# A change to a kernel

A Trainium2 kernel in Tile for eight cores. Each change is traced through the code before it is run; then its result is given, and at the end why.

## The inputs

From the reference program:

~~~python
kernel_name = 'mk_seq_preln_d1_jaxref_r4_0d9228'
~~~

The reference program's inputs, by name, type and shape, before any split over the cores:

~~~text
L0_attn_x: bfloat16 [2, 2048, 256]
L0_attn_Wq: bfloat16 [256, 256]
L0_attn_bq: bfloat16 [256]
L0_attn_Wk: bfloat16 [256, 256]
L0_attn_bk: bfloat16 [256]
L0_attn_Wv: bfloat16 [256, 256]
L0_attn_bv: bfloat16 [256]
L0_attn_Wo: bfloat16 [256, 256]
L0_attn_bo: bfloat16 [256]
L0_attn_nrope_freq: bfloat16 [1]
L0_ffn_gate_w: bfloat16 [8, 256]
L0_ffn_w_up: bfloat16 [8, 768, 256]
L0_ffn_w_down: bfloat16 [8, 256, 384]
L0_ffn_sg_gate: bfloat16 [384, 256]
L0_ffn_sg_up: bfloat16 [384, 256]
L0_ffn_sg_down: bfloat16 [256, 384]
~~~

## The kernel

This version passes the check below.

~~~python
import math
import numpy as np
from concourse import mybir
from concourse.libnrt import (
    PhysicalAddress,
    get_dma_mask_from_physical,
    logical_to_physical_core_id,
)
import concourse.bass as bass
BF = mybir.dt.bfloat16
F32 = mybir.dt.float32
U32 = mybir.dt.uint32
AF = mybir.ActivationFunctionType
ALU = mybir.AluOpType
ET = mybir.EngineType
ALL8 = ("core_a", "core_b", "hbm")
GROUPS = [list(range(8))]
EPS = 1e-5
PI_LO = 3.1415925
def input_shard_spec():
    return {
        "L0_attn_x": ("core_a", ("core_b", "hbm"), None),
        "L0_ffn_w_up": (ALL8, None, None),
        "L0_ffn_w_down": (ALL8, None, None),
    }
def rank_address(arm, rank):
    logical = arm.logical - arm.logical % 8 + rank
    phys = logical_to_physical_core_id(logical, arm.node_id_4, trn_type="TRN2")
    return PhysicalAddress.from_phys(phys, node_id=arm.node_id_4)
def send_to(cc, arm, rank, out_ap, in_ap, sem):
    pa = rank_address(arm, rank)
    mask = get_dma_mask_from_physical(arm.pa.phys, pa.phys)
    cc.remote_dma(
        out_ap,
        in_ap,
        remote_sem=sem,
        pid=pa.pnc,
        routing_id=pa.rid,
        dma_engine_mask=mask,
    )
def arrivals_at(arm, rank, senders):
    me = rank_address(arm, rank)
    return sum(bin(get_dma_mask_from_physical(rank_address(arm, r).phys, me.phys)).count("1") for r in senders)
def kernel(tc, ins, outs):
    nc = tc.nc
    x_d = ins["L0_attn_x"]
    out = outs[0]
    part = np.arange(128)
    d = part % 64
    spatial = d >= 32
    j = (d - 32) % 16
    cols = np.zeros((128, 4), np.float32)
    cols[:, 0] = np.where(spatial, -j / 16.0, 0.0)
    cols[:, 1] = np.where(spatial, 2.0 * math.pi / 2047.0 * (1 - 3e-7), 0.0)
    cols[:, 2] = np.where(d < 48, 1.0, -1.0)
    cols[:, 3] = -math.pi / 2
    cols_d = nc.inline_tensor(cols, name="rope_cols")
    off_d = nc.inline_tensor(
        np.repeat(np.arange(4, dtype=np.float32)[:, None] * 512, 128, 1), name="rope_off")
    ident_d = nc.inline_tensor(np.eye(128).astype(mybir.dt.np(BF)), name="ident")
    with (
        tc.sbuf_pool(name="const", bufs=1) as cp,
        tc.sbuf_pool(name="work", bufs=1) as wp,
        tc.psum_pool(name="ps", bufs=1) as pp,
        tc.manual_schedule(engines={ET.PE, ET.Activation, ET.DVE}),
    ):
        def big(name, dt=F32):
            w = 512 if dt == F32 else 1024
            return pp.tile([128, 2, w], dt, name=name, tag="sc", bufs=3)
        def acc_tile(name, dt=F32):
            return pp.tile([128, 512 if dt == F32 else 1024], dt, name=name, tag="acc", bufs=2)
        x_sb = cp.tile([128, 4, 256], BF, name="x_sb")
        xr = x_d[0].rearrange("(a p) e -> p a e", p=128)
        freq = cp.tile([128, 1], BF, name="freq")
        rcol = cp.tile([128, 4], F32, name="rcol")
        ident = cp.tile([128, 128], BF, name="ident_b")
        wqk = cp.tile([128, 2, 2, 256], BF, name="wqk")
        wv = cp.tile([128, 2, 256], BF, name="wv")
        wo = cp.tile([128, 2, 256], BF, name="wo")
        brow = cp.tile([1, 2, 256], BF, name="brow")
        bvc = cp.tile([128, 2], BF, name="bvc")
        bob = cp.tile([128, 256], BF, name="bob")
        gate = cp.tile([8, 256], BF, name="gate")
        raw_up = cp.tile([128, 2, 6, 256], BF, name="raw_up")
        raw_dn = cp.tile([128, 2, 2, 384], BF, name="raw_dn")
        offc = cp.tile([128, 1], F32, name="offc")
        nc.sync.dma_start(out=x_sb[:, 0:2], in_=xr[:, 0:2])
        nc.scalar.dma_start(out=freq[:], in_=ins["L0_attn_nrope_freq"][None, :].to_broadcast([128, 1]))
        nc.sync.dma_start(out=x_sb[:, 2:4], in_=xr[:, 2:4])
        nc.scalar.dma_start(out=rcol[:], in_=cols_d[:, :])
        nc.scalar.dma_start(out=ident[:], in_=ident_d[:, :])
        def load_row(i, n):
            nc.sync.dma_start(out=brow[:, i], in_=ins[n][None, :])
        def load_kp(t, n):
            nc.sync.dma_start(out=t, in_=ins[n][:, :].rearrange("(k p) e -> p k e", p=128))
        load_kp(wqk[:, 0], "L0_attn_Wk")
        load_kp(wqk[:, 1], "L0_attn_Wq")
        load_row(0, "L0_attn_bk")
        load_row(1, "L0_attn_bq")
        load_kp(wv[:], "L0_attn_Wv")
        nc.sync.dma_start(out=raw_up[:, 0], in_=ins["L0_ffn_w_up"][0].rearrange("(f p) e -> p f e", p=128))
        nc.sync.dma_start(out=raw_dn[:, 0], in_=ins["L0_ffn_w_down"][0].rearrange("(k p) f -> p k f", p=128))
        nc.sync.dma_start(out=bvc[:], in_=ins["L0_attn_bv"][:].rearrange("(k p) -> p k", p=128))
        nc.sync.dma_start(out=raw_up[:, 1, 0:3], in_=ins["L0_ffn_sg_gate"][:, :].rearrange("(f p) e -> p f e", p=128))
        nc.sync.dma_start(out=raw_up[:, 1, 3:6], in_=ins["L0_ffn_sg_up"][:, :].rearrange("(f p) e -> p f e", p=128))
        nc.sync.dma_start(out=raw_dn[:, 1], in_=ins["L0_ffn_sg_down"][:, :].rearrange("(k p) f -> p k f", p=128))
        load_kp(wo[:], "L0_attn_Wo")
        nc.sync.dma_start(out=bob[:], in_=ins["L0_attn_bo"][None, :].to_broadcast([128, 256]))
        nc.sync.dma_start(out=gate[:], in_=ins["L0_ffn_gate_w"][:, :])
        ones = cp.tile([128, 512], BF, name="ones")
        nc.vector.memset(ones[:], 1.0)
        def warm(n):
            wt = acc_tile("warm")
            for _ in range(n):
                nc.tensor.matmul(wt[:], ones[:, 0:128], ones[:], start=True, stop=True)
        warm(11)
        nc.scalar.preload_act_table(AF.Silu)
        th = cp.tile([128, 1], F32, name="th")
        nc.scalar.activation(th[:], freq[:], AF.Tanh, scale=0.5)
        mhalf = cp.tile([128, 2], F32, name="mhalf")
        pos = cp.tile([128, 512], F32, name="pos")
        iota8 = cp.tile([128, 8], F32, name="iota8")
        def rstd_of(var_ap, n, name):
            ve = wp.tile([128, n], F32, name=name + "_ve", bufs=2)
            nc.vector.tensor_scalar(ve[:], var_ap, EPS, None, ALU.add)
            r = wp.tile([128, n], F32, name=name + "_r", bufs=2)
            nc.gpsimd.tensor_tensor(r[:], ve[:], mhalf[:, 0:n], ALU.pow)
            return r
        wsw = cp.tile([128, 2, 2, 256], BF, name="wsw")
        def swap_cols(src, dst, eng):
            s = src.rearrange("p (g t c) -> p g t c", t=2, c=16)
            t = dst.rearrange("p (g t c) -> p g t c", t=2, c=16)
            eng(t[:, :, 0], s[:, :, 1])
            eng(t[:, :, 1], s[:, :, 0])
        mv = cp.tile([128, 4, 2], F32, name="mv")
        xn = cp.tile([128, 4, 256], BF, name="xn")
        xnT = cp.tile([128, 2, 512], BF, name="xnT")
        u = cp.tile([128, 512], F32, name="u")
        ua = cp.tile([128, 512], F32, name="ua")
        sin_t = cp.tile([128, 512], BF, name="sin_t")
        cos_t = cp.tile([128, 512], BF, name="cos_t")
        swap_cols(wqk[:, 0].rearrange("p k e -> p (k e)"), wsw[:, 0].rearrange("p k e -> p (k e)"), nc.scalar.copy)
        rs = []
        bsw = cp.tile([1, 2, 256], BF, name="bsw")
        base = cp.tile([128, 1], F32, name="base")
        invf = cp.tile([128, 1], F32, name="invf")
        invs = cp.tile([128, 1], F32, name="invs")
        uoff = cp.tile([128, 1], F32, name="uoff")
        with tc.manual_schedule(engines={ET.Pool}):
            nc.gpsimd.memset(mhalf[:], -0.5)
            pid = nc.gpsimd.partition_id()
            nc.gpsimd.dma_start(out=offc[:], in_=off_d[bass.ds(pid % 4, 1), :].rearrange("a p -> p a"))
            nc.gpsimd.iota(pos[:], pattern=[[1, 512]], base=0, channel_multiplier=0, allow_small_or_imprecise_dtypes=True)
            for hh in range(2):
                sts = []
                for t in (hh * 2, hh * 2 + 1):
                    st = wp.tile([128, 6], F32, name="st", bufs=4)
                    nc.vector.bn_stats(st[:], x_sb[:, t])
                    sts.append(st)
                for t in (hh * 2, hh * 2 + 1):
                    nc.vector.bn_aggr(mv[:, t], sts[t % 2][:])
                rs.append(rstd_of(mv[:, hh * 2:hh * 2 + 2, 1], 2, "ln1"))
                if hh == 0:
                    nc.vector.tensor_scalar(base[:], th[:], 1700.0, 10000.0, ALU.mult, ALU.add)
                    nc.gpsimd.tensor_tensor(invf[:], base[:], rcol[:, 0:1], ALU.pow)
            nc.gpsimd.iota(iota8[:], pattern=[[1, 8]], base=0, channel_multiplier=0, allow_small_or_imprecise_dtypes=True)
            swap_cols(wqk[:, 1].rearrange("p k e -> p (k e)"), wsw[:, 1].rearrange("p k e -> p (k e)"), nc.gpsimd.tensor_copy)
            swap_cols(brow[:, 0:2].rearrange("p a e -> p (a e)"), bsw[:].rearrange("p a e -> p (a e)"), nc.gpsimd.tensor_copy)
        bcol = cp.tile([128, 8], F32, name="bcol")
        def bias_columns():
            bps = acc_tile("bps")
            for i in range(2):
                for m in range(2):
                    c = (i * 2 + m) * 2
                    nc.tensor.matmul(bps[:, c:c + 1], brow[:, i, m * 128:(m + 1) * 128], ones[0:1, 0:1], start=True, stop=True)
                    nc.tensor.matmul(bps[:, c + 1:c + 2], bsw[:, i, m * 128:(m + 1) * 128], ones[0:1, 0:1], start=True, stop=True)
            nc.vector.tensor_copy(bcol[:], bps[:, 0:8])
        def hs(hh):
            return slice(hh * 256, hh * 256 + 256)
        def transpose_half(hh):
            r1 = rs[hh]
            tp = acc_tile("tp", BF)
            for q in range(2):
                t = hh * 2 + q
                nc.vector.tensor_scalar(xn[:, t], x_sb[:, t], mv[:, t, 0:1], r1[:, q:q + 1], ALU.subtract, ALU.mult)
                for k in range(2):
                    nc.tensor.transpose(tp[:, k * 256 + q * 128:k * 256 + (q + 1) * 128], xn[:, t, k * 128:(k + 1) * 128], ident[:])
            return tp
        def evac_half(hh, tp):
            nc.scalar.copy(xnT[:, :, hs(hh)], tp[:, 0:512].rearrange("p (k q) -> p k q", k=2))
        def cos_half(hh):
            nc.scalar.activation(cos_t[:, hs(hh)], ua[:, hs(hh)], AF.Sin, bias=rcol[:, 3:4])
        def abs_half(hh):
            nc.vector.scalar_tensor_tensor(ua[:, hs(hh)], u[:, hs(hh)], -1.0, u[:, hs(hh)], ALU.mult, ALU.max)
        kT_t = [cp.tile([128, 1024], BF, name=f"kT{s}") for s in range(4)]
        vv_t = [cp.tile([128, 1040], BF, name=f"vv{s}") for s in range(4)]
        kT = [t[:].rearrange("p (m t) -> p m t", m=2) for t in kT_t]
        vv = [t[:].rearrange("p (c h e) -> p c h e", c=4, h=4) for t in vv_t]
        qT = cp.tile([128, 2, 512], BF, name="qT")
        nc.gpsimd.memset(vv[0][:, :, :, 64:65], 1.0)
        def project(i, m, hh, ps):
            for v, w in enumerate((wqk, wsw)):
                for k in range(2):
                    nc.tensor.matmul(ps[:, v * 256:(v + 1) * 256], w[:, i, k, m * 128:(m + 1) * 128], xnT[:, k, hs(hh)], start=(k == 0), stop=(k == 1))
            return ps
        def rope(ps, i, m, hh, dst, add=nc.vector):
            c = (i * 2 + m) * 2
            ta = wp.tile([128, 256], BF, name="ta", bufs=4)
            tb = wp.tile([128, 256], BF, name="tb", bufs=4)
            nc.vector.scalar_tensor_tensor(ta[:], ps[:, 0:256], bcol[:, c:c + 1], cos_t[:, hs(hh)], ALU.add, ALU.mult)
            nc.vector.scalar_tensor_tensor(tb[:], ps[:, 256:512], bcol[:, c + 1:c + 2], sin_t[:, hs(hh)], ALU.add, ALU.mult)
            add.tensor_tensor(dst[:, hs(hh)], ta[:], tb[:], ALU.add)
        def bank(name):
            return big(name)[:, 0]
        tp0 = transpose_half(0)
        nc.vector.tensor_tensor(invs[:], invf[:], rcol[:, 1:2], ALU.mult)
        nc.vector.tensor_scalar(uoff[:], offc[:], invs[:], -PI_LO, ALU.mult, ALU.add)
        nc.vector.tensor_scalar(u[:], pos[:], invs[:], uoff[:], ALU.mult, ALU.add)
        evac_half(0, tp0)
        nc.scalar.activation(sin_t[:], u[:], AF.Sin, scale=rcol[:, 2:3])
        abs_half(0)
        cos_half(0)
        tp1 = transpose_half(1)
        bias_columns()
        abs_half(1)
        pk00 = project(0, 0, 0, bank("pk00"))
        pq00 = project(1, 0, 0, bank("pq00"))
        evac_half(1, tp1)
        cos_half(1)
        nc.scalar.preload_act_table(AF.Exp)
        rope(pk00, 0, 0, 0, kT[0][:, 0])
        rope(pq00, 1, 0, 0, qT[:, 0])
        pk01 = project(0, 0, 1, bank("pk01"))
        rope(pk01, 0, 0, 1, kT[0][:, 0])
        pq01 = project(1, 0, 1, acc_tile("pq01"))
        rope(pq01, 1, 0, 1, qT[:, 0])
        pk1 = [project(0, 1, hh, acc_tile(f"pk1{hh}")) for hh in range(2)]
        for hh in range(2):
            rope(pk1[hh], 0, 1, hh, kT[0][:, 1], nc.gpsimd)
        def own_q1():
            pq1 = [project(1, 1, hh, acc_tile(f"pq1{hh}")) for hh in range(2)]
            for hh in range(2):
                rope(pq1[hh], 1, 1, hh, qT[:, 1])
        def own_v():
            for a in range(2):
                vps = acc_tile(f"vps{a}")
                for t in (a * 2, a * 2 + 1):
                    for k in range(2):
                        nc.tensor.matmul(vps[:, (t % 2) * 256:(t % 2 + 1) * 256], xnT[:, k, t * 128:(t + 1) * 128], wv[:, k], start=(k == 0), stop=(k == 1))
                nc.vector.tensor_copy(vv[0][:, a * 2:a * 2 + 2, :, 0:64], vps[:].rearrange("p (b h e) -> p b h e", b=2, h=4))
        def exchange(bufs, stream):
            with tc.collective(replica_groups=GROUPS, shared_outs=[bufs[s][:] for s in (1, 2, 3)], sems=3, stream=stream) as cc:
                for arm in tc.SwitchCoreId([ET.Pool], n=256):
                    r = arm.logical % 8
                    for s in (1, 2, 3):
                        send_to(cc, arm, r // 4 * 4 + (r - s) % 4, bufs[s][:], bufs[0][:], cc.sems[s - 1])
                for s in (1, 2, 3):
                    cc.wait_inc(cc.sems[s - 1], 16, acquire=[bufs[s][:]])
        wt_own = cp.tile([128, 2304], BF, name="wt_own")
        wt_sh = cp.tile([128, 2304], BF, name="wt_sh")
        wt_all = cp.tile([128, 8, 2304], BF, name="wt_all")
        def tr_up(which, dst, k):
            tp = acc_tile("tw", BF) if which == 0 else big("tw", BF)[:, 0]
            for f in range(6):
                nc.tensor.transpose(tp[:, f * 128:(f + 1) * 128], raw_up[:, which, f, k * 128:(k + 1) * 128], ident[:])
            nc.vector.tensor_copy(dst[:, k * 768:(k + 1) * 768], tp[:, 0:768])
        def tr_down(which, dst):
            tp = acc_tile("tw2", BF) if which == 0 else big("tw2", BF)[:, 0]
            for f in range(3):
                for k in range(2):
                    c = (f * 2 + k) * 128
                    nc.tensor.transpose(tp[:, c:c + 128], raw_dn[:, which, k, f * 128:(f + 1) * 128], ident[:])
            nc.vector.tensor_copy(dst[:, 1536:2304], tp[:, 0:768])
        def gather_weights():
            with tc.collective(replica_groups=GROUPS, shared_outs=[wt_all[:]], sems=1, stream="w") as cc:
                inc = cc.remote_dma_broadcast_einops(wt_all[:], wt_own[:], remote_sem=cc.sems[0], repeat="R p f -> S p R f")
                cc.wait_inc(cc.sems[0], inc, acquire=[wt_all[:]])
        gateT = cp.tile([128, 2, 8], BF, name="gateT")
        def tr_gate():
            gps = big("gps", BF)[:, 0]
            for k in range(2):
                nc.tensor.transpose(gps[:, k * 8:(k + 1) * 8], gate[:, k * 128:(k + 1) * 128], ident[0:8, 0:8])
            nc.vector.tensor_copy(gateT[:].rearrange("p k e -> p (k e)"), gps[:, 0:16])
        def scores(half, m, s, c2):
            sc = big("sc")
            for kc in range(2):
                for jj in range(2):
                    nc.tensor.matmul(
                        sc[:, jj, kc * 256:(kc + 1) * 256],
                        kT[s][jj * 64:(jj + 1) * 64, m, (c2 * 2 + kc) * 128:(c2 * 2 + kc + 1) * 128],
                        qT[jj * 64:(jj + 1) * 64, m, half * 256:(half + 1) * 256],
                        start=True, stop=True)
            return sc
        def exps(sc, s):
            if s == 0:
                p = wp.tile([128, 2, 512], BF, name="p0", bufs=8)
            else:
                p = wp.tile([128, 2, 512], BF, name="p", bufs=6)
            nc.scalar.activation(p[:], sc[:], AF.Exp, scale=0.125)
            return p
        def attn_av(acc, p, m, s, c2, first, last):
            for kc in range(2):
                for jj in range(2):
                    for qt in range(2):
                        f = first and kc == 0 and jj == 0 and qt == 0
                        nc.tensor.matmul(
                            acc[:, qt, jj],
                            p[:, jj, kc * 256 + qt * 128:kc * 256 + (qt + 1) * 128],
                            vv[s][:, c2 * 2 + kc, m * 2 + jj],
                            start=f, stop=(last and kc == 1), skip_group_check=True)
        ao = [cp.tile([128, 2, 4, 64], BF, name=f"ao{h}") for h in range(2)]
        lsum = [cp.tile([128, 2, 2, 2], F32, name=f"lsum{h}") for h in range(2)]
        xb = cp.tile([128, 4, 256], F32, name="xb")
        def residual():
            bw = big("bw")[:, 0]
            for k in range(2):
                nc.tensor.matmul(bw[:, 0:256], bvc[:, k:k + 1].to_broadcast([128, 128]), wo[:, k], start=(k == 0), stop=(k == 1))
            bsum = cp.tile([128, 256], F32, name="bsum")
            nc.vector.tensor_tensor(bsum[:], bw[:, 0:256], bob[:], ALU.add)
            for t in range(4):
                nc.gpsimd.tensor_tensor(xb[:, t], x_sb[:, t], bsum[:], ALU.add)
        def normalise(half, m, acc):
            nc.vector.tensor_copy(lsum[half][:, :, m], acc[:, :, :, 64])
            rl = wp.tile([128, 2, 2, 1], F32, name="rl", bufs=2)
            nc.vector.reciprocal(rl[:, :, :, 0], lsum[half][:, :, m])
            nc.vector.tensor_tensor(ao[half][:, :, m * 2:m * 2 + 2], acc[:, :, :, 0:64], rl[:].to_broadcast([128, 2, 2, 64]), ALU.mult)
        fins = {key: cp.tile([128, 8, w], BF, name=f"fin{key[0]}{key[1]}") for key, w in (((0, 0), 512), ((1, 0), 256), ((1, 1), 256))}
        def clear_fins():
            for f in fins.values():
                nc.gpsimd.memset(f[:, 1:8], 0.0)
        class Half:
            pass
        def chain(half):
            h = Half()
            def misc(name, dt=F32):
                if half == 0:
                    return big(name, dt)[:, 0]
                return acc_tile(name, dt)
            def stage_wo_t():
                tp = misc("tp2", BF)
                for k in range(2):
                    for qt in range(2):
                        nc.tensor.transpose(tp[:, k * 256 + qt * 128:k * 256 + (qt + 1) * 128], ao[half][:, qt, k * 2:k * 2 + 2].rearrange("p h e -> p (h e)"), ident[:])
                h.aoT = wp.tile([128, 2, 256], BF, name="aoT", bufs=2)
                nc.vector.tensor_copy(h.aoT[:].rearrange("p k q -> p (k q)"), tp[:, 0:512])
            def stage_wo():
                ps = misc("ops")
                for qt in range(2):
                    o = ps[:, qt * 256:(qt + 1) * 256]
                    for k in range(2):
                        nc.tensor.matmul(o, h.aoT[:, k, qt * 128:(qt + 1) * 128], wo[:, k], start=(k == 0), stop=(k == 1))
                h.x2 = wp.tile([128, 2, 256], F32, name="x2", bufs=2)
                mv2 = wp.tile([128, 2, 2], F32, name="mv2", bufs=2)
                nc.vector.tensor_tensor(h.x2[:].rearrange("p a b -> p (a b)"), ps[:], xb[:, half * 2:half * 2 + 2].rearrange("p a b -> p (a b)"), ALU.add)
                for qt in range(2):
                    st = wp.tile([128, 6], F32, name="st", bufs=4)
                    nc.vector.bn_stats(st[:], h.x2[:, qt])
                    nc.vector.bn_aggr(mv2[:, qt], st[:])
                h.mv2, h.r2 = mv2, rstd_of(mv2[:, :, 1], 2, "ln2")
            def stage_xn():
                mv2, r2 = h.mv2, h.r2
                h.xn2 = wp.tile([128, 2, 256], BF, name="xn2", bufs=2)
                for qt in range(2):
                    nc.vector.tensor_scalar(h.xn2[:, qt], h.x2[:, qt], mv2[:, qt, 0:1], r2[:, qt:qt + 1], ALU.subtract, ALU.mult)
            def stage_xt():
                h.xT = wp.tile([128, 2, 256], BF, name="xT", bufs=2)
                tp = misc("tp3", BF)
                for k in range(2):
                    for qt in range(2):
                        nc.tensor.transpose(tp[:, k * 256 + qt * 128:k * 256 + (qt + 1) * 128], h.xn2[:, qt, k * 128:(k + 1) * 128], ident[:])
                nc.vector.tensor_copy(h.xT[:].rearrange("p k q -> p (k q)"), tp[:, 0:512])
            def stage_gate():
                lg = misc("lg")
                for qt in range(2):
                    for k in range(2):
                        nc.tensor.matmul(lg[:, qt * 8:(qt + 1) * 8], h.xT[:, k, qt * 128:(qt + 1) * 128], gateT[:, k], start=(k == 0), stop=(k == 1))
                lgs = wp.tile([128, 2, 8], F32, name="lgs", bufs=2)
                nc.vector.tensor_copy(lgs[:].rearrange("p a b -> p (a b)"), lg[:, 0:16])
                mx = wp.tile([128, 2, 8], F32, name="mx", bufs=2)
                mi = wp.tile([128, 2, 8], U32, name="mi", bufs=2)
                for qt in range(2):
                    nc.vector.max(mx[:, qt], lgs[:, qt])
                dl = wp.tile([128, 2], F32, name="dl", bufs=2)
                nc.vector.tensor_tensor(dl[:], mx[:, :, 0], mx[:, :, 1], ALU.subtract)
                h.tw = wp.tile([128, 2], F32, name="tw", bufs=2)
                h.dl = dl
                for qt in range(2):
                    nc.vector.max_index(mi[:, qt], mx[:, qt], lgs[:, qt])
                mf = wp.tile([128, 2, 2, 1], F32, name="mf", bufs=2)
                nc.vector.tensor_copy(mf[:, :, :, 0], mi[:, :, 0:2])
                oh = wp.tile([128, 2, 2, 8], F32, name="oh", bufs=2)
                nc.vector.tensor_tensor(oh[:], iota8[:, None, None, :].to_broadcast([128, 2, 2, 8]), mf[:].to_broadcast([128, 2, 2, 8]), ALU.is_equal)
                h.oh = oh
            def stage_comb():
                oh = h.oh
                nc.scalar.activation(h.tw[:], h.dl[:], AF.Tanh, scale=0.5)
                w12 = wp.tile([128, 2, 2, 1], F32, name="w12", bufs=2)
                nc.vector.tensor_scalar(w12[:, :, 0, 0], h.tw[:], 0.5, 0.5, ALU.mult, ALU.add)
                nc.vector.tensor_scalar(w12[:, :, 1, 0], h.tw[:], -0.5, 0.5, ALU.mult, ALU.add)
                nc.vector.tensor_tensor(oh[:], oh[:], w12[:].to_broadcast([128, 2, 2, 8]), ALU.mult)
                h.comb = wp.tile([128, 2, 8], BF, name="comb", bufs=2)
                nc.vector.tensor_tensor(h.comb[:], oh[:, :, 0], oh[:, :, 1], ALU.add)
                h.cbs = wp.tile([128, 8, 256], BF, name="cbs", bufs=2)
                h.xs = wp.tile([128, 8, 2, 256], BF, name="xs", bufs=2)
            def stage_cb(g):
                cb = misc("cb")
                for e in range(2):
                    for qt in range(2):
                        c = e * 256 + qt * 128
                        nc.tensor.matmul(cb[:, c:c + 128], h.comb[:, qt, g * 2 + e:g * 2 + e + 1].to_broadcast([128, 128]), ident[:], start=True, stop=True)
                nc.scalar.copy(h.cbs[:, g * 2:g * 2 + 2].rearrange("p e q -> p (e q)"), cb[:])
            def stage_xs(e):
                nc.vector.tensor_tensor(h.xs[:, e], h.xT[:], h.cbs[:, None, e].to_broadcast([128, 2, 256]), ALU.mult)
            h.wo_t, h.wo, h.xn, h.xt, h.gate, h.comb_, h.cb, h.xs_ = stage_wo_t, stage_wo, stage_xn, stage_xt, stage_gate, stage_comb, stage_cb, stage_xs
            return h
        halves = [chain(h) for h in range(2)]
        order = [(h, m, 0, c) for m in range(2) for h in range(2) for c in range(2)]
        order += [(h, m, s, c) for h in range(2) for s in (1, 2, 3) for m in range(2) for c in range(2)]
        fillers = {
            0: [own_q1],
            1: [own_v, lambda: exchange(vv_t, "v")],
            4: [lambda: tr_up(0, wt_own, 0)],
            5: [lambda: tr_up(0, wt_own, 1)],
            6: [lambda: tr_down(0, wt_own), gather_weights],
            11: [lambda: tr_up(1, wt_sh, 0)],
            13: [lambda: tr_up(1, wt_sh, 1)],
            15: [lambda: tr_down(1, wt_sh)],
            16: [tr_gate, clear_fins],
            17: [residual],
        }
        hA, hB = halves
        for k, st in ((21, hA.wo_t), (22, hA.wo), (24, hA.xn), (26, hA.xt), (27, hA.gate), (29, hA.comb_)):
            fillers.setdefault(k, []).append(st)
        LOOK = 2
        n = len(order)
        sc_q, p_q, accs = {}, {}, {}
        def emit_scores(i):
            sc_q[i] = scores(*order[i])
        own_at = {8: (0, 0, 0), 9: (0, 0, 1), 10: (0, 1, 0), 11: (0, 1, 1), 22: (1, 0, 0), 24: (1, 0, 1), 26: (1, 1, 0), 28: (1, 1, 1)}
        def emit_av(i):
            h, m, s, c = order[i]
            first = (h, m) not in accs
            if first:
                accs[(h, m)] = acc_tile("acc")[:, 0:260].rearrange("p (a b e) -> p a b e", a=2, b=2)
            last = s == 3 and c == 1
            attn_av(accs[(h, m)], p_q[i], m, s, c, first, last)
            if last:
                normalise(h, m, accs[(h, m)])
        for i in range(LOOK):
            emit_scores(i)
        exchange(kT_t, "k")
        for i in range(n):
            p_q[i] = exps(sc_q[i], order[i][2])
            if i + LOOK < n:
                emit_scores(i + LOOK)
            if i >= 1 and order[i - 1][2]:
                emit_av(i - 1)
            if i in own_at:
                h_, m_, c_ = own_at[i]
                emit_av(order.index((h_, m_, 0, c_)))
            for f in fillers.get(i, []):
                f()
        nc.scalar.preload_act_table(AF.Silu)
        dst_all = out[:, :, :].flatten_outer_dims().rearrange("(r h t p) e -> h p r t e", r=8, h=2, t=2, p=128)
        def finish(half, qts, yp):
            c0, c1 = qts[0] * 256, (qts[-1] + 1) * 256
            fin = fins[(half, qts[0])]
            nc.vector.tensor_tensor(fin[:, 0], yp[:, c0:c1], halves[half].x2[:].rearrange("p a b -> p (a b)")[:, c0:c1], ALU.add)
            with tc.collective(replica_groups=GROUPS, shared_outs=[fin[:, 1:8]], sems=1, stream=f"fin{half}{qts[0]}") as cc:
                for arm in tc.SwitchCoreId([ET.Pool], n=256):
                    r = arm.logical % 8
                    if r == 0:
                        cc.wait_entry_barrier(synchronizes=[])
                        cc.wait_inc(cc.sems[0], arrivals_at(arm, 0, range(1, 8)), acquire=[fin[:, 1:8]])
                    else:
                        send_to(cc, arm, 0, fin[:, r], fin[:, 0], cc.sems[0])
            for i, t in enumerate(qts):
                nc.sync.dma_start(out=dst_all[half][:, :, t], in_=fin[:, :, i * 256:(i + 1) * 256])
        def weights(e):
            return wt_sh[:] if e == 0 else wt_all[:, e - 1]
        def plain(h, es):
            us = [(h, e, f, 0, 256) for e in es for f in range(3)]
            return [us[i:i + 2] for i in range(0, len(us), 2)]
        groups = plain(0, [0]) + plain(0, range(1, 9)) + plain(1, range(5))
        for q in range(2):
            for e in range(5, 9):
                groups.append([(1, e, f, q * 128, 128) for f in range(3)])
        yps = {}
        def up(group):
            gu = big("gu")
            guf = gu[:].rearrange("p a b -> p (a b)")
            wd = group[0][4]
            ng = len(group)
            for b, (h, e, f, q0, _) in enumerate(group):
                w = weights(e)
                hf = halves[h]
                for part_ in range(2):
                    for k in range(2):
                        c0 = k * 768 + part_ * 384 + f * 128
                        o0 = b * 2 * wd + part_ * wd
                        xin = hf.xT[:, k, q0:q0 + wd] if part_ == 0 or e == 0 else hf.xs[:, e - 1, k, q0:q0 + wd]
                        nc.tensor.matmul(guf[:, o0:o0 + wd], w[:, c0:c0 + 128], xin, start=(k == 0), stop=(k == 1))
            v = guf[:, 0:ng * 2 * wd].rearrange("p (b g q) -> p b g q", b=ng, g=2)
            s = wp.tile([128, 512], BF, name="s", bufs=4)
            hh = wp.tile([128, 512], BF, name="h", bufs=4)
            sv = s[:, 0:ng * wd].rearrange("p (b q) -> p b q", b=ng)
            hv = hh[:, 0:ng * wd].rearrange("p (b q) -> p b q", b=ng)
            nc.scalar.activation(sv, v[:, :, 0], AF.Silu)
            nc.vector.tensor_tensor(hv, sv, v[:, :, 1], ALU.mult)
            return hv
        def down(group, hv):
            for b, (h, e, f, q0, wd) in enumerate(group):
                if h not in yps:
                    yps[h] = acc_tile("yp")
                w = weights(e)
                for qt in range(q0 // 128, (q0 + wd) // 128):
                    c0 = qt * 128 - q0
                    nc.tensor.matmul(yps[h][:, qt * 256:(qt + 1) * 256], hv[:, b, c0:c0 + 128], w[:, 1536 + f * 256:1536 + (f + 1) * 256],
                                     start=(e == 0 and f == 0 and qt == 0), stop=(e == 8 and f == 2), skip_group_check=True)
            h, e, f, q0, wd = group[-1]
            if (e, f) == (8, 2):
                finish(h, list(range(q0 // 128, (q0 + wd) // 128)), yps[h])
        steps = {
            0: [lambda: hA.xs_(1)],
            1: [lambda: hA.xs_(2), lambda: hA.cb(2), hB.wo_t],
            2: [lambda: hA.xs_(3), hB.wo],
            3: [lambda: hA.xs_(4), lambda: hA.cb(3)],
            4: [lambda: hA.xs_(5), hB.xn],
            5: [lambda: hA.xs_(6), hB.xt],
            6: [lambda: hA.xs_(7), hB.gate],
            7: [hB.comb_],
            8: [lambda: hB.cb(0)],
            9: [lambda: hB.cb(1), lambda: hB.xs_(0), lambda: hB.xs_(1)],
            10: [lambda: hB.cb(2), lambda: hB.xs_(2), lambda: hB.xs_(3)],
            11: [lambda: hB.cb(3), lambda: hB.xs_(4), lambda: hB.xs_(5)],
            12: [lambda: hB.xs_(6), lambda: hB.xs_(7)],
        }
        hv = {}
        hv[0] = up(groups[0])
        emit_av(n - 1)
        hA.cb(0)
        hv[1] = up(groups[1])
        hA.xs_(0)
        hA.cb(1)
        for i, g in enumerate(groups):
            if i + 2 < len(groups):
                hv[i + 2] = up(groups[i + 2])
            for st in steps.get(i, []):
                st()
            down(g, hv[i])
~~~

## The check

Each version is built for the chip and then run in the instruction-level simulator with its race detector on. The run must end, and the outputs must be finite and agree with the reference within bounds. A version can fail by a data race, a semaphore race, a deadlock, NaN or inf, wrong values, a read of memory that it has not written, or a refusal by the build. The simulator fills memory that was never written with NaN and refuses most reads of bytes that still belong to an earlier tile. Tile gives a tile its slot at its first write; tiles of one tag take their slots in the order in which the code first writes them, while other ready work may be reordered; a deadlock over slots is found when the kernel is built. The race detector takes semaphore waits and drains, with what follows from them, as order. Queue order serves between TensorE's matmuls and transposes, except in the row-tile case below; on another engine it does not order a compute instruction's write after an earlier compute instruction's read, whatever the distance. It also counts as data races, when nothing orders them, two engines on one PSUM bank and 32-partition quadrant, reads included; two matmuls from different row tiles of one tiling mode into one bank and quadrant; and two Pool instructions in which different Q7 cores both read or both write the same 16 partitions, the cores being counted from each operand's start partition. A wait on an engine's compute instruction covers its earlier compute instructions. Most reads of SBUF or PSUM bytes last written under another tensor's name are refused, padding included.

## Change 1, to the kernel above

~~~diff
--- before.py
+++ after.py
@@ -164,8 +164,8 @@
                     nc.vector.tensor_scalar(base[:], th[:], 1700.0, 10000.0, ALU.mult, ALU.add)
                     nc.gpsimd.tensor_tensor(invf[:], base[:], rcol[:, 0:1], ALU.pow)
             nc.gpsimd.iota(iota8[:], pattern=[[1, 8]], base=0, channel_multiplier=0, allow_small_or_imprecise_dtypes=True)
+            swap_cols(brow[:, 0:2].rearrange("p a e -> p (a e)"), bsw[:].rearrange("p a e -> p (a e)"), nc.gpsimd.tensor_copy)
             swap_cols(wqk[:, 1].rearrange("p k e -> p (k e)"), wsw[:, 1].rearrange("p k e -> p (k e)"), nc.gpsimd.tensor_copy)
-            swap_cols(brow[:, 0:2].rearrange("p a e -> p (a e)"), bsw[:].rearrange("p a e -> p (a e)"), nc.gpsimd.tensor_copy)
         bcol = cp.tile([128, 8], F32, name="bcol")
         def bias_columns():
             bps = acc_tile("bps")
@@ -188,10 +188,6 @@
             return tp
         def evac_half(hh, tp):
             nc.scalar.copy(xnT[:, :, hs(hh)], tp[:, 0:512].rearrange("p (k q) -> p k q", k=2))
-        def cos_half(hh):
-            nc.scalar.activation(cos_t[:, hs(hh)], ua[:, hs(hh)], AF.Sin, bias=rcol[:, 3:4])
-        def abs_half(hh):
-            nc.vector.scalar_tensor_tensor(ua[:, hs(hh)], u[:, hs(hh)], -1.0, u[:, hs(hh)], ALU.mult, ALU.max)
         kT_t = [cp.tile([128, 1024], BF, name=f"kT{s}") for s in range(4)]
         vv_t = [cp.tile([128, 1040], BF, name=f"vv{s}") for s in range(4)]
         kT = [t[:].rearrange("p (m t) -> p m t", m=2) for t in kT_t]
@@ -201,46 +197,60 @@
         def project(i, m, hh, ps):
             for v, w in enumerate((wqk, wsw)):
                 for k in range(2):
-                    nc.tensor.matmul(ps[:, v * 256:(v + 1) * 256], w[:, i, k, m * 128:(m + 1) * 128], xnT[:, k, hs(hh)], start=(k == 0), stop=(k == 1))
+                    nc.tensor.matmul(ps[v], w[:, i, k, m * 128:(m + 1) * 128], xnT[:, k, hs(hh)], start=(k == 0), stop=(k == 1))
             return ps
-        def rope(ps, i, m, hh, dst, add=nc.vector):
+        def rope(ps, i, m, cs, dst, add=None, act=False):
             c = (i * 2 + m) * 2
-            ta = wp.tile([128, 256], BF, name="ta", bufs=4)
-            tb = wp.tile([128, 256], BF, name="tb", bufs=4)
-            nc.vector.scalar_tensor_tensor(ta[:], ps[:, 0:256], bcol[:, c:c + 1], cos_t[:, hs(hh)], ALU.add, ALU.mult)
-            nc.vector.scalar_tensor_tensor(tb[:], ps[:, 256:512], bcol[:, c + 1:c + 2], sin_t[:, hs(hh)], ALU.add, ALU.mult)
-            add.tensor_tensor(dst[:, hs(hh)], ta[:], tb[:], ALU.add)
+            n = cs.stop - cs.start
+            ta = wp.tile([128, 512], BF, name="ta", bufs=4)
+            tb = wp.tile([128, 512], BF, name="tb", bufs=4)
+            for v, (t, tab) in enumerate(((ta, cos_t), (tb, sin_t))):
+                if act:
+                    pa = wp.tile([128, 512], BF, name="pa", bufs=4)
+                    nc.scalar.activation(pa[:, 0:n], ps[v], AF.Identity, bias=bcol[:, c + v:c + v + 1])
+                    nc.vector.tensor_tensor(t[:, 0:n], pa[:, 0:n], tab[:, cs], ALU.mult)
+                else:
+                    nc.vector.scalar_tensor_tensor(t[:, 0:n], ps[v], bcol[:, c + v:c + v + 1], tab[:, cs], ALU.add, ALU.mult)
+            def final():
+                (add or nc.vector).tensor_tensor(dst[:, cs], ta[:, 0:n], tb[:, 0:n], ALU.add)
+            return final
+        def two(ps):
+            return ps[:, 0:256], ps[:, 256:512]
         def bank(name):
             return big(name)[:, 0]
         tp0 = transpose_half(0)
         nc.vector.tensor_tensor(invs[:], invf[:], rcol[:, 1:2], ALU.mult)
         nc.vector.tensor_scalar(uoff[:], offc[:], invs[:], -PI_LO, ALU.mult, ALU.add)
         nc.vector.tensor_scalar(u[:], pos[:], invs[:], uoff[:], ALU.mult, ALU.add)
+        nc.vector.scalar_tensor_tensor(ua[:], u[:], -1.0, u[:], ALU.mult, ALU.max)
         evac_half(0, tp0)
         nc.scalar.activation(sin_t[:], u[:], AF.Sin, scale=rcol[:, 2:3])
-        abs_half(0)
-        cos_half(0)
+        nc.scalar.activation(cos_t[:], ua[:], AF.Sin, bias=rcol[:, 3:4])
         tp1 = transpose_half(1)
+        warm(2)
+        pk00 = project(0, 0, 0, two(bank("pk00")))
         bias_columns()
-        abs_half(1)
-        pk00 = project(0, 0, 0, bank("pk00"))
-        pq00 = project(1, 0, 0, bank("pq00"))
+        pq00 = project(1, 0, 0, two(bank("pq00")))
         evac_half(1, tp1)
-        cos_half(1)
         nc.scalar.preload_act_table(AF.Exp)
-        rope(pk00, 0, 0, 0, kT[0][:, 0])
-        rope(pq00, 1, 0, 0, qT[:, 0])
-        pk01 = project(0, 0, 1, bank("pk01"))
-        rope(pk01, 0, 0, 1, kT[0][:, 0])
-        pq01 = project(1, 0, 1, acc_tile("pq01"))
-        rope(pq01, 1, 0, 1, qT[:, 0])
-        pk1 = [project(0, 1, hh, acc_tile(f"pk1{hh}")) for hh in range(2)]
-        for hh in range(2):
-            rope(pk1[hh], 0, 1, hh, kT[0][:, 1], nc.gpsimd)
+        f0 = rope(pk00, 0, 0, hs(0), kT[0][:, 0])
+        f1 = rope(pq00, 1, 0, hs(0), qT[:, 0])
+        f0()
+        f1()
+        pk01 = project(0, 0, 1, two(bank("pk01")))
+        pq01 = project(1, 0, 1, two(acc_tile("pq01")))
+        f0 = rope(pk01, 0, 0, hs(1), kT[0][:, 0], act=True)
+        f0()
+        f1 = rope(pq01, 1, 0, hs(1), qT[:, 0])
+        f1()
+        def own_k1():
+            for hh in range(2):
+                rope(project(0, 1, hh, two(acc_tile(f"pk1{hh}"))), 0, 1, hs(hh), kT[0][:, 1], nc.gpsimd)()
         def own_q1():
-            pq1 = [project(1, 1, hh, acc_tile(f"pq1{hh}")) for hh in range(2)]
+            pq1 = big("pq1")
             for hh in range(2):
-                rope(pq1[hh], 1, 1, hh, qT[:, 1])
+                project(1, 1, hh, (pq1[:, 0, hs(hh)], pq1[:, 1, hs(hh)]))
+            rope((pq1[:, 0], pq1[:, 1]), 1, 1, slice(0, 512), qT[:, 1], act=True)()
         def own_v():
             for a in range(2):
                 vps = acc_tile(f"vps{a}")
@@ -325,9 +335,6 @@
             nc.vector.reciprocal(rl[:, :, :, 0], lsum[half][:, :, m])
             nc.vector.tensor_tensor(ao[half][:, :, m * 2:m * 2 + 2], acc[:, :, :, 0:64], rl[:].to_broadcast([128, 2, 2, 64]), ALU.mult)
         fins = {key: cp.tile([128, 8, w], BF, name=f"fin{key[0]}{key[1]}") for key, w in (((0, 0), 512), ((1, 0), 256), ((1, 1), 256))}
-        def clear_fins():
-            for f in fins.values():
-                nc.gpsimd.memset(f[:, 1:8], 0.0)
         class Half:
             pass
         def chain(half):
@@ -417,17 +424,22 @@
         order = [(h, m, 0, c) for m in range(2) for h in range(2) for c in range(2)]
         order += [(h, m, s, c) for h in range(2) for s in (1, 2, 3) for m in range(2) for c in range(2)]
         fillers = {
-            0: [own_q1],
-            1: [own_v, lambda: exchange(vv_t, "v")],
+            0: [own_k1, lambda: exchange(kT_t, "k")],
+            1: [own_q1],
+            2: [own_v, lambda: exchange(vv_t, "v")],
             4: [lambda: tr_up(0, wt_own, 0)],
             5: [lambda: tr_up(0, wt_own, 1)],
             6: [lambda: tr_down(0, wt_own), gather_weights],
             11: [lambda: tr_up(1, wt_sh, 0)],
             13: [lambda: tr_up(1, wt_sh, 1)],
             15: [lambda: tr_down(1, wt_sh)],
-            16: [tr_gate, clear_fins],
+            16: [tr_gate],
             17: [residual],
         }
+        def clear_fin(key):
+            nc.vector.memset(fins[key][:, 1:8], 0.0)
+        for k, key in ((12, (0, 0)), (14, (1, 0)), (18, (1, 1))):
+            fillers.setdefault(k, []).append(lambda key=key: clear_fin(key))
         hA, hB = halves
         for k, st in ((21, hA.wo_t), (22, hA.wo), (24, hA.xn), (26, hA.xt), (27, hA.gate), (29, hA.comb_)):
             fillers.setdefault(k, []).append(st)
@@ -448,7 +460,6 @@
                 normalise(h, m, accs[(h, m)])
         for i in range(LOOK):
             emit_scores(i)
-        exchange(kT_t, "k")
         for i in range(n):
             p_q[i] = exps(sc_q[i], order[i][2])
             if i + LOOK < n:
~~~

### Trace

1. Hunks in order.
   - Pool block: the `brow`→`bsw` swap moves ahead of the `wqk[:, 1]`→`wsw[:, 1]` swap.
   - `cos_half` and `abs_half` go.
   - `project` writes `ps[v]`, a pair of PSUM views.
   - `rope` takes a slice `cs`. Tags `ta` and `tb` widen from 256 to 512 bf16, tag `pa` is new (bufs=4), an ACT path is added, and the final add becomes a closure.
   - Prologue: `ua` and `cos_t` are computed at full width; `warm(2)` takes one more `acc` tile; `pk00` is projected before `bias_columns`.
   - `own_k1` becomes a filler at 0, with `exchange(kT_t, "k")` after it. `own_q1` moves to 1 and uses one `sc` tile. `own_v` and the `v` exchange move to 2.
   - `clear_fins` on Pool becomes three DVE memsets at 12, 14 and 18.

2. Pool swap order. Both copies read DMA-loaded tiles (`brow`, `wqk`) and write `bsw` and `wsw[:, 1]`, which nothing wrote before. `bias_columns` reads `bsw` and `pq00` reads `wsw[:, 1]`, each under its own name. Neither copy reads the other's output, and every operand starts at partition 0, so the Q7 cores keep their own partitions. The reorder makes `bsw` available sooner and puts the `wsw[:, 1]` copies behind it on Pool.

3. `ua` and `cos_t`. `nc.vector.scalar_tensor_tensor(ua[:], u[:], -1.0, u[:], ...)` follows the write of `u` on DVE. Both tensor inputs start at partition 0, so they share a quadrant. The cosine reads all 512 columns of `ua` and writes all of `cos_t` before any `rope`. No call to the two deleted helpers remains.

4. Slots of `acc` (2 banks). First writes run: warm, tp0, tp1, warm2, bps, pq01, pk10, pk11, vps0, vps1.
   - warm has slot 0 and tp0 slot 1. tp1 takes slot 0 once the first warm matmuls end.
   - warm2 needs tp0 released, that is `evac_half(0, tp0)`.
   - Can bps deadlock against `evac_half(1, tp1)`, which is written later? The free slot is either warm2's, released by PE alone, or tp1's. In the second case PE waits for ACT, whose order is evac 0, sin, cos, evac 1. Cos needs `ua`, which precedes the half 1 normalisation on DVE, and evac 1 needs the tp1 transposes, already ahead on PE. Nothing there needs bps or `bcol`, so no cycle forms under either choice.
   - pq01 then needs the other slot, released by the `bcol` copy or by evac 1.

5. PE prologue. `project(0, 0, 0, ...)` needs `xnT` half 0 (evac 0), `wqk[:, 0]` and `wsw[:, 0]` (ACT copy). `bias_columns` needs `brow` and `bsw`. The first `rope` comes after the `bcol` copy on DVE, so `bcol` is written before every read, including the ACT bias reads, which cross engines through Tile's dependency.

6. Slots of `sc` (3, two banks each). First writes: pk00→0, pq00→1, pk01→2, sc0→0, sc1→1, sc2→2, sc3→0 after exp 0, pq1→1 after exp 1, sc4→1 after pq1's Identities.
   - ACT order is Identity×2 for pk01, exp 0, exp 1, Identity×2 for pq1, exp 2.
   - PE order is scores 0, 1, 2, pk10, pk11, scores 3, pq1, scores 4.
   - Does any wait close a loop? pq1 waits for exp 1, its Identities wait for pq1, exp 2 waits only for sc2 and ACT order, and scores 4 waits for pq1's Identities. Each arrow points backwards in the listing.

7. Data for m=1. `order[4]` is (0, 1, 0, 0) and its scores are emitted at i=2, before filler 2. `own_k1` ran at i=0 and `own_q1` at i=1, so `kT[0][:, 1]` and `qT[:, 1]` are already written in program order. On DVE the pk1 products precede the pq1 products, and `kT[0][:, 1]` is added on Pool from SBUF operands only.

8. PSUM groups in pq1. `(pq1[:, 0, hs(hh)], pq1[:, 1, hs(hh)])` puts plain and swapped products in separate banks. For hh=0, bank v columns 0:256 get k=0 start, then k=1. For hh=1, start clears that bank's has_written bits but not the data, as the Trainium skill's PSUM page states, and the hh=0 sums are already complete. Each output is 256 fp32 within one bank. Reading starts after all eight matmuls are emitted, so the same-bank dependency covers both halves.

9. Engines on one bank. With `act=True` both `ps[0]` and `ps[1]` are read by ACT; with `act=False` both are read by DVE. pk01 keeps both halves in one bank, read by ACT alone; DVE then multiplies `pa` with the table, all SBUF. No bank is read by two engines at once.

10. ACT operand legality. The Identity input is fp32 PSUM, the output bf16 SBUF, and the bias `bcol[:, c + v:c + v + 1]` a [128,1] fp32 column. The skill's ScalarE page lists identity among functions with a 1 ULP budget and says cheap functions are filler in every set, so the exp set serves it. One extra bf16 rounding enters before the product, which is itself rounded to bf16 in `ta`; that is the same size as existing error.

11. Slots of `ta`, `tb`, `pa`. `pa` is allocated four times in all (two in pk01, two in pq1), so no slot is reused. The fifth `ta` (pk10) needs pk00's `f0()`, emitted long before. Every reader takes `0:n`, exactly what that tile's writer filled, so stale columns 256:512 are never read.

12. Space, in bytes per partition with 32-byte padding. Large constants:
   - inputs `x_sb`, `ident`, `wqk`, `wv`, `wo`, `brow`, `bob`, `gate` 8448; raw weights 9216; `ones`, `pos`, `wsw` 5120; `xn`, `xnT` 4096; `u`, `ua`, tables 6144; `bsw` 1024.
   - `kT`, `vv`, `qT` 18560; `wt_*` 46080; `ao`, `xb`, `bsum` 7168; `fins` 16384.
   - Sum 122240, and 16 small tiles add 512: 122752.
   Work: `ta`, `tb`, `pa` 12288; `p0`, `p` 28672; `aoT`, `x2`, `xn2`, `xT` 10240; `cbs`, `xs` 24576; `s`, `h` 8192; small tiles 1472: 85440. Total 208192 against about 212,800 (about 208 KiB). It fits with about 4,600 to spare, after growth of 8192.

13. Exchange k. It is now traced after `own_k1`, so `bufs[0][:]` holds all four quarters, the Pool adds included. Scores 8, emitted at i=6, are the first to read `kT[1]`, and Pool needs nothing later than filler 0 for that exchange. `own_v` at 2 precedes scores 8 on PE, so the `v` exchange cannot block behind it either. `gather_weights` is still traced last, at 6.

14. The fins. DVE memsets `fin[:, 1:8]` at i=12, 14 and 18, all below n=32, with `key=key` binding each key. Can a peer's write meet the memset on rank 0? `shared_outs=[fin[:, 1:8]]` is opened after `finish` writes `fin[:, 0]` on DVE, and Tile orders the collective after the tracked memset; a wait on that later DVE write covers the earlier memset. On other ranks the output DMA reads the zeros, and its dependency on the DVE write of `fin[:, 0]` also covers them. The Pool memset took no explicit wait away with it.

15. Weighing. No certain fault was found. The riskiest new access is `warm(2)` followed by bps in the two-slot `acc` tag, closed by `evac_half(1, tp1)` needing only tp1 and earlier ACT work. Next are the SBUF total, which holds by about 4,600 bytes, and the DVE memset beside remote writes, closed by the declared `shared_outs`. The forecast is that the version ends, without a race, with values in bounds.

Verdict before the run: it passes the check (chance of passing: 88 in 100).

### Result

The version passed the check.

## Why change 1 passed

A near version read memory that it had not written, or went out of bounds:

~~~text
concourse.bass_interp.WorkerFailure: Worker process crashed during simulation: 2 (exit code 1), 3 (exit code 1), 4 (exit code 1), 5 (exit code 1), 6 (exit code 1), 7 (exit code 1), 8 (exit code 1)
Worker 2 raised RuntimeError: Attempt to read data for sbuf tensor fin00_308 (id: 75) accessed memory that's partially uninitialized
(The other workers' errors are in this exception's `raised`, and on stderr.)
~~~

From that version to this one:

~~~diff
--- before.py
+++ after.py
@@ -437,4 +437,8 @@
             17: [residual],
         }
+        def clear_fin(key):
+            nc.vector.memset(fins[key][:, 1:8], 0.0)
+        for k, key in ((12, (0, 0)), (14, (1, 0)), (18, (1, 1))):
+            fillers.setdefault(k, []).append(lambda key=key: clear_fin(key))
         hA, hB = halves
         for k, st in ((21, hA.wo_t), (22, hA.wo), (24, hA.xn), (26, hA.xt), (27, hA.gate), (29, hA.comb_)):
~~~

The weakest place was `fin[:, 1:8]` on seven of the eight cores. In `finish` only `r == 0` receives remote data there; every other arm runs `send_to(cc, arm, 0, fin[:, r], fin[:, 0], cc.sems[0])` and leaves its own seven blocks alone. Yet every core then runs `nc.sync.dma_start(out=dst_all[half][:, :, t], in_=fin[:, :, i * 256:(i + 1) * 256])`, which reads all eight blocks.

The change deletes `clear_fins`, the only local writer of those blocks, and puts `nc.vector.memset(fins[key][:, 1:8], 0.0)` at fillers 12, 14 and 18 instead. All three run before any `finish`, once per tile.

The near version lacks exactly those four lines. Seven workers, 2 to 8, crashed; the one error printed, worker 2's, is a read of `fin00_308` that was "partially uninitialized". In the code only the output DMAs of `finish` read blocks 1 to 7 of that tile, and the worker missing from the list is likely rank 0, which the senders fill; the message names neither.

The rule, that a read of unwritten bytes is refused, comes from the check and the message; who writes the blocks comes from the code. What the near version would store on a chip was not run.

The trace in hindsight. Step 14 decided it: it binds each key to a memset before `finish` and says of the other ranks that "the output DMA reads the zeros". Step 15 still ranked the `warm(2)` slots as riskiest, above this.

Step 13 is false in "`gather_weights` is still traced last, at 6": the three collectives in `finish` are traced later. Its conclusion does not depend on that.

Step 12's sum recounts to 122752 + 85440 = 208192 bytes, about 4,600 below about 212,800. Step 14's "Tile orders the collective after the tracked memset" rests on builder behaviour that is not printed. The pass settles the doubts about slots and space; the doubt about that ordering it settles for the simulator only.

To carry over. When a clear of a receive buffer is moved to another engine or place, list which ranks receive no data into it but still read it whole, and check that each buffer is cleared before that read.
